# A change to a kernel

A Trainium2 kernel in raw Bass. Each change is traced through the code before it is run; then its result is given, and at the end why.

## The inputs

From the reference program:

~~~python
kernel_name = 'mk_flamingo_gated_d2_seqx_r8_d09d7f'
~~~

The reference program's inputs, by name, type and shape:

~~~text
x: float32 [8, 128, 256]
ctx_2048: float32 [8, 128, 256]
mask_Bx1x2048_fk1: float32 [8, 1, 256]
g_xattn: float32 [2]
g_ffn: float32 [2]
L0_xattn_Wq: float32 [128, 128]
L0_xattn_bq: float32 [128]
L0_xattn_Wk: float32 [128, 128]
L0_xattn_bk: float32 [128]
L0_xattn_Wv: float32 [128, 128]
L0_xattn_bv: float32 [128]
L0_ffn_sim_matrix: float32 [256, 16]
L0_ffn_gates: float32 [16]
L0_ffn_q_proj: float32 [16, 256, 128]
L0_ffn_k_proj: float32 [16, 256, 128]
L0_ffn_v_proj: float32 [16, 256, 128]
L0_ffn_o_proj: float32 [16, 128, 256]
L1_xattn_w: float32 [256]
L1_xattn_u: float32 [256]
L1_ffn_wg: float32 [256, 8]
L1_ffn_W: float32 [8, 256, 256]
L1_ffn_b: float32 [8, 256]
~~~

## The kernel

This version passes the check below. Parts that the changes do not touch are left out, as marked.

~~~python
from contextlib import ExitStack
import concourse.bass as bass
from concourse import mybir
ALU = mybir.AluOpType
ACT = mybir.ActivationFunctionType
AX = mybir.AxisListType
F32 = mybir.dt.float32
F32R = mybir.dt.float32r
U32 = mybir.dt.uint32
P = 128
NH = 16
HD = P // NH
QUADS = NH // 4
# ... lines 14 to 17 left out
def head_of(quad, j):
    return 8 * (quad // 2) + 2 * j + quad % 2
class Tally:
    def __init__(self, sem):
        self.sem, self.n = sem, 0
    def step(self, instruction):
        instruction.then_inc(self.sem, 1)
        self.n += 1
        return self.n
class Bank:
    def __init__(self, psum):
        self.psum, self.reader = psum, None
    def take(self, engine, sem, value):
        if self.reader is not None:
            engine.wait_ge(*self.reader)
        self.reader = (sem, value)
        return self.psum
def flamingo_two_layers(nc, x, ctx, ctxT, mask, maskT, g_xattn, g_ffn, wqT, wkT, wvT, bq, bk, bv, sim, gates,
                        wqkv, wo, wkv_w, wkv_u, wg, w1T, b1, out):
    NB, _, T = x.shape
    CC = T // P
    NE = wqkv.shape[0]
    QKV = wqkv.shape[2]
# ... lines 41 to 45 left out
    with es:
        def sb(name, shape, dt=F32):
            return es.enter_context(nc.sbuf_tensor(name, shape, dt))
        def sem(name):
            return es.enter_context(nc.semaphore(name))
# ... lines 51 to 53 left out
        ctx_b = [sb(f"ctx_b{i}", [P, T]) for i in range(2)]
# ... lines 55 to 66 left out
        ones = sb("ones", [P, P])
        zeros = sb("zeros", [P, P])
        minus_half = sb("minus_half", [P, NE])
# ... lines 70 to 73 left out
        sel_q_hi, sel_q_lo, sel_k_hi, sel_k_lo = (
            arena[:, n * QUADS * P:(n + 1) * QUADS * P].rearrange("p (q n) -> p q n", q=QUADS) for n in range(4))
        sel_aux_q, sel_aux_k = (
            arena[:, (2 + n) * NB * P:(3 + n) * NB * P].rearrange("p (b n) -> p b n", b=NB) for n in range(2))
        q_stack0, q_stack1, q_stack_max, k_stack = (
            arena[:, (4 + n) * QUADS * T:(5 + n) * QUADS * T].rearrange("p (q t) -> p q t", q=QUADS)
            for n in range(4))
        q_stack = [q_stack0, q_stack1]
        sel_max = sb("sel_max", [2 * NH, QUADS, P], F32R)
# ... lines 83 to 86 left out
        aux_q, aux_k = sb("aux_q", [P, T], F32R), sb("aux_k", [P, T], F32R)
        bn6 = sb("bn6", [P, NB, 6])
        mv = sb("mv", [P, NB, 2])
        var_eps, rstd = sb("var_eps", [P, NB]), sb("rstd", [P, NB])
# ... lines 91 to 97 stand in the diff
        max_rows = sb("max_rows", [2 * NH, T], F32R)
        probs = sb("probs", [P, 8, CC, T])
        o_raw = sb("o_raw", [P, 2, T])
        o_den = sb("o_den", [P, CC, 2 * NH // 2])
        o_tok = sb("o_tok", [P, CC, P])
        bn6f, mvf = sb("bn6f", [P, 6]), sb("mvf", [P, 2])
        vef, rstdf = sb("vef", [P, 1]), sb("rstdf", [P, 1])
        xn_f = sb("xn_f", [P, T])
        sq_junk = sb("sq_junk", [P, T])
        nsq, rnorm = sb("nsq", [P, NB]), sb("rnorm", [P, NB])
        xT_hi, xT_lo = (sb(n, [P, NB, CC, P], F32R) for n in ("xT_hi", "xT_lo"))
        simn = sb("simn", [P, CC, NE])
        sim_sq = sb("sim_sq", [P, CC, NE])
        sim_r = sb("sim_r", [P, NE])
        sim_hi, sim_lo = sb("sim_hi", [P, CC, NE], F32R), sb("sim_lo", [P, CC, NE], F32R)
        sgate = sb("sgate", [P, NE])
        lg, gated, pos, fb = (sb(n, [P, NB, NE]) for n in ("lg", "gated", "pos", "fb"))
        top8, topi_f = sb("top8", [P, NB, 8]), sb("topi_f", [P, NB, 8])
        topi = sb("topi", [P, NB, 8], U32)
        inact, gmax, esum, ersum = (sb(n, [P, NB]) for n in ("inact", "gmax", "esum", "ersum"))
        w_e, w_et = sb("w_e", [P, NB, NE]), sb("w_et", [P, NB, NE])
        w_raw, w_hi, w_lo = ([sb(f"{n}{i}", [P, CC, QKV], d) for i in range(2)]
# ... lines 120 to 127 stand in the diff
        scr, pat, patT = sb("scr", [P, P]), sb("pat", [P, P]), sb("patT", [P, P])
        row_m, row_nm, row_s, row_r = (sb(n, [P, 1]) for n in ("row_m", "row_nm", "row_s", "row_r"))
        ao_hi, ao_lo = sb("ao_hi", [P, P], F32R), sb("ao_lo", [P, P], F32R)
        acc_odd = q_f
        w_full, u_full = sb("w_full", [P, CC, P]), sb("u_full", [P, CC, P])
        kn = ctx_b[0]
# ... lines 134 to 146 left out
        nm1, s1, r1 = sb("nm1", [P, 1]), sb("s1", [P, 1]), sb("r1", [P, 1])
        combT = sb("combT", [NE1, P])
        acc1 = k_f
        bank = [es.enter_context(nc.psum_tensor(f"bank{i}", [P, 512], F32)) for i in range(8)]
# ... lines 151 to 157 stand in the diff
        vef_ready, rstd_ready, xn_ready, qk_mm, v_mm = (
            sem(n) for n in ("vef_ready", "rstd_ready", "xn_ready", "qk_mm", "v_mm"))
        kf_ready, qk_split, v_ready, q_mm, k_mm, q_stacked, k_stacked = (
            sem(n) for n in ("kf_ready", "qk_split", "v_ready", "q_mm", "k_mm", "q_stacked", "k_stacked"))
        p1_done, p1_read, negmax_ready, max_T, max_copied, max_mm, q_max_ready = (
            sem(n) for n in ("p1_done", "p1_read", "negmax_ready", "max_T", "max_copied", "max_mm", "q_max_ready"))
        p2_done, exp_done, av_done, o_read, o_T, otok_ready, o_back, x1_ready = (
            sem(n) for n in ("p2_done", "exp_done", "av_done", "o_read", "o_T", "otok_ready", "o_back", "x1_ready"))
        ve2_ready, rstd2_ready, xn2_ready, xn2_T, xT_ready, sq_done = (
            sem(n) for n in ("ve2_ready", "rstd2_ready", "xn2_ready", "xn2_T", "xT_ready", "sq_done"))
        simsq_ready, simsum_mm, simsum_ready, simr_ready, sg_exp = (
            sem(n) for n in ("simsq_ready", "simsum_mm", "simsum_ready", "simr_ready", "sg_exp"))
        routed, nsq_ready, rnorm_ready, gated_ready, exp_w, lg_read = (
            sem(n) for n in ("routed", "nsq_ready", "rnorm_ready", "gated_ready", "exp_w", "lg_read"))
        whi_ready, wlo_ready, shi_ready, slo_ready, moe_mm, moe_read = (
            sem(n) for n in ("whi_ready", "wlo_ready", "shi_ready", "slo_ready", "moe_mm", "moe_read"))
        qk_T, qkT_ready, scored, scr_ready, pat_exp, pat_ready, pat_T, patT_ready, ao_mm, ao_ready = (
            sem(n) for n in ("qk_T", "qkT_ready", "scored", "scr_ready", "pat_exp", "pat_ready", "pat_T",
                             "patT_ready", "ao_mm", "ao_ready"))
        oproj_mm, oproj_read, ve3_ready, rstd3_ready, kn_ready, kn_T, kT_ready = (
            sem(n) for n in ("oproj_mm", "oproj_read", "ve3_ready", "rstd3_ready", "kn_ready", "kn_T", "kT_ready"))
        arg1_ready, e1_ready, arg2_ready, e2_ready, ev_ready, e2v_ready, y_ready, y_T, x3_ready = (
            sem(n) for n in ("arg1_ready", "e1_ready", "arg2_ready", "e2_ready", "ev_ready", "e2v_ready", "y_ready",
                             "y_T", "x3_ready"))
        ve4_ready, rstd4_ready, xn4_ready, xn4_T, x4_split, lg4_mm, nm4_ready, ex4_ready, comb_ready = (
            sem(n) for n in ("ve4_ready", "rstd4_ready", "xn4_ready", "xn4_T", "x4_split", "lg4_mm", "nm4_ready",
                             "ex4_ready", "comb_ready"))
        comb_T, combT_ready, bias_mm, acc4_ready, l1_mm, l1_read, xout_ready, wkv_used = (
            sem(n) for n in ("comb_T", "combT_ready", "bias_mm", "acc4_ready", "l1_mm", "l1_read", "xout_ready",
                             "wkv_used"))
# ... lines 188 to 201 stand in the diff
            if n % 2 == 0:
                k = n // 2
                return (o_hi[:, 2 * k:2 * k + 2, :], o_lo[:, 2 * k:2 * k + 2, :],
                        wo[2 * k:2 * k + 2].rearrange("e h c -> h e c"))
            c, k = divmod(n // 2, NE1 // 2)
# ... lines 207 to 211 left out
        def _(sp):
            def load_side(n):
                sp.dma_start(pairs(s_raw[n % 2][:]), side_part(n)[2]).then_inc(s_in[n % 2], 16)
            def load_expert(e):
                sp.dma_start(w_raw[e % 2][:], wqkv[e].rearrange("(c p) n -> p c n", p=P)).then_inc(w_in[e % 2], 16)
            sp.dma_start(x_sb[:], x.rearrange("b p t -> p b t")).then_inc(ld_x, 16)
            sp.dma_start(ctx_b[0][:], ctx[0]).then_inc(ctx_in[0], 16)
            for dst, src in ((wqT_sb, wqT), (wkT_sb, wkT), (wvT_sb, wvT)):
                sp.dma_start(dst[:], src).then_inc(ld_wts, 16)
            for dst, src in ((bq_sb, bq), (bk_sb, bk), (bv_sb, bv)):
                sp.dma_start(dst[:], src).then_inc(ld_wts, 16)
            sp.wait_ge(consts, 1)
            for s in range(4):
                sp.dma_start(mask8[32 * s:32 * s + NB, :], mask).then_inc(ld_mask8, 16)
            sp.dma_start(mask_bc[:], mask.partition_broadcast(P)).then_inc(ld_mask, 16)
            sp.dma_start(mask_col[:], maskT.rearrange("(c p) b -> p c b", p=P)).then_inc(ld_mask, 16)
            for dst, src in ((gx_sb[:], g_xattn.partition_broadcast(P)), (gf_sb[:], g_ffn.partition_broadcast(P)),
                             (gates_sb[:], gates.partition_broadcast(P)),
                             (sim_sb[:], sim.rearrange("(c p) e -> p c e", p=P))):
                sp.dma_start(dst, src).then_inc(ld_small, 16)
            sp.dma_start(ctx_b[1][:], ctx[1]).then_inc(ctx_in[1], 16)
            for dst, src in ((wg_sb[:], wg.rearrange("(c p) e -> p c e", p=P)), (b1_sb[:], b1),
                             (w_sb[:], wkv_w),
                             (u_sb[:], wkv_u),
                             (ctxT_sb[:], ctxT.rearrange("(c p) b t -> p c b t", p=P))):
                sp.dma_start(dst, src).then_inc(ld_late, 16)
# ... lines 238 to 257 stand in the diff
                load_expert(e)
                sp.wait_ge(shi_ready, e - 1)
                sp.wait_ge(slo_ready, e - 1)
                load_side(e)
            for b in range(NB):
                sp.wait_ge(xout_ready, b + 1)
                sp.dma_start(out[b], x_sb[:, b, :]).then_inc(out_done, 16)
            sp.wait_ge(out_done, 16 * NB)
        @block.gpsimd
        def _(eng):
            g = nc.gpsimd
            made = Tally(consts)
# ... lines 270 to 273 left out
            eng.wait_ge(consts, made.n)
# ... lines 275 to 280 left out
            made.step(g.iota(iota_e[:], pattern=[[1, NE]], base=0, channel_multiplier=0,
                             allow_small_or_imprecise_dtypes=True))
            for i in range(2):
                made.step(g.memset(v_pad[i][:], 0.0))
            eng.wait_ge(consts, made.n)
            for i in range(2):
                by_pair = v_pad[i][:].rearrange("p c (g i) n -> p (c g) i n", i=2)
# ... lines 288 to 294 stand in the diff
            g.tensor_tensor(sim_r[:], sim_sq[:, 0, :], minus_half[:], ALU.pow).then_inc(simr_ready, 1)
            def expert_lo(e):
                eng.wait_ge(w_in[e % 2], 16 * (e // 2 + 1))
                eng.wait_ge(whi_ready, e + 1)
                if e >= 2:
                    eng.wait_ge(moe_mm, NB * (e - 1))
                g.tensor_tensor(w_lo[e % 2][:], w_raw[e % 2][:], w_hi[e % 2][:].bitcast(F32),
                                ALU.subtract).then_inc(wlo_ready, 1)
            def side_lo(n):
                eng.wait_ge(s_in[n % 2], 16 * (n // 2 + 1))
# ... lines 305 to 316 stand in the diff
                if e >= 2:
                    expert_lo(e)
                side_lo(e)
            for _, proj, wkv, last in TAIL:
# ... lines 321 to 329 left out
                if proj is not None:
                    eng.wait_ge(ve3_ready, proj + 1)
                    g.tensor_tensor(rstd[:, 0:1], var_eps[:, 0:1], minus_half[:, 0:1], ALU.pow).then_inc(rstd3_ready, 1)
                if wkv is not None:
                    eng.wait_ge(ve4_ready, wkv + 1)
                    g.tensor_tensor(rstd[:, 1:2], var_eps[:, 1:2], minus_half[:, 0:1], ALU.pow).then_inc(rstd4_ready, 1)
        @block.scalar
        def _(act):
# ... lines 338 to 341 left out
            a.activation(sgate[:], gates_sb[:], ACT.Exp, scale=-1.0).then_inc(sg_exp, 1)
            def expert_hi(e):
                act.wait_ge(w_in[e % 2], 16 * (e // 2 + 1))
                if e >= 2:
                    act.wait_ge(moe_mm, NB * (e - 1))
                a.activation(w_hi[e % 2][:], w_raw[e % 2][:], ACT.Copy).then_inc(whi_ready, 1)
# ... lines 348 to 394 stand in the diff
                if e >= 2:
                    expert_hi(e)
                side_hi(e)
            for att, proj, wkv, last in TAIL:
                if wkv is not None:
# ... lines 400 to 402 left out
                    a.activation(kT[:], bank[6][:, 0:T].rearrange("p (c t) -> p c t", c=CC), ACT.Copy).then_inc(kT_ready, 1)
                if att is not None:
# ... lines 405 to 407 left out
                    a.activation(qkT[:], bank[4][:, 0:2 * P].rearrange("p (c t) -> p c t", c=2),
                                 ACT.Copy).then_inc(qkT_ready, 1)
# ... lines 410 to 430 left out
        def _(eng):
# ... lines 432 to 449 left out
            for t, parts in ((sel_q_hi, (0, 1)), (sel_q_lo, (2,)), (sel_k_hi, (0, 2)), (sel_k_lo, (1,))):
                for quad in range(QUADS):
                    half, odd = divmod(quad, 2)
                    src = ident[:, 64 * half:64 * half + 64].rearrange("p (j n) -> p j n", n=16)[
                        :, :, HD * odd:HD * (odd + 1)]
                    dst = t[:, quad, :].rearrange("p (j n) -> p j n", j=4)
# ... lines 456 to 491 left out
            v.memset(pq[:, :, 0:1], 0.0).then_inc(setup_done, 1)
            def prepare(b):
                if b == 0:
                    eng.wait_ge(rstd_ready, 1)
                else:
                    eng.wait_ge(qk_mm, b)
                v.tensor_scalar(xn[:], x_sb[:, b, :], mv[:, b, 0:1], rstd[:, b:b + 1], ALU.subtract,
                                ALU.mult).then_inc(xn_ready, 1)
            def project(b):
                eng.wait_ge(ld_wts, 96)
                eng.wait_ge(qk_mm, b + 1)
                v.scalar_tensor_tensor(q_f[:], bank[5][:, 0:T], bq_sb[:], mask_bc[:, b, :], ALU.add,
                                       ALU.mult).then_inc(dve, 1)
                d.n += 1
                nq = d.n
                v.scalar_tensor_tensor(k_f[:], bank[5][:, T:2 * T], bk_sb[:], mask_bc[:, b, :], ALU.add,
                                       ALU.mult).then_inc(kf_ready, 1)
                if b >= 1:
                    eng.wait_ge(k_mm, 2 * b)
                eng.wait_ge(dve, nq)
                nq = d.step(v.tensor_copy(q_hi[:], q_f[:]))
                eng.wait_ge(kf_ready, b + 1)
                nk = d.step(v.tensor_copy(k_hi[:], k_f[:]))
                eng.wait_ge(dve, nq)
                d.step(v.tensor_tensor(q_lo[:], q_f[:], q_hi[:].bitcast(F32), ALU.subtract))
                eng.wait_ge(dve, nk)
                v.tensor_tensor(k_lo[:], k_f[:], k_hi[:].bitcast(F32), ALU.subtract).then_inc(qk_split, 1)
            def spread_values(b):
                eng.wait_ge(v_mm, b + 1)
# ... lines 521 to 538 stand in the diff
                    eng.wait_ge(max_T, b)
# ... lines 540 to 555 stand in the diff
                then(v.reciprocal(o_den[:].rearrange("p c (g i) -> p (c g) i", i=2), cols[:, :, 16:18]))
                then(v.tensor_tensor(o_den[:], o_den[:], mask_col[:, :, b:b + 1].to_broadcast([P, CC, NH]), ALU.mult))
                if b >= 1:
                    eng.wait_ge(o_back, b)
                v.tensor_tensor(o_tok[:].rearrange("p c (g i n) -> p (c g) i n", i=2, n=HD),
                                cols[:, :, 0:16].rearrange("p g (i n) -> p g i n", i=2),
                                o_den[:].rearrange("p c (g i) -> p (c g) i", i=2).unsqueeze(3).to_broadcast(
                                    [P, CC * NH // 2, 2, HD]), ALU.mult).then_inc(otok_ready, 1)
            def add_attention(b):
                eng.wait_ge(tanh_done, 2)
                eng.wait_ge(o_back, b + 1)
                v.scalar_tensor_tensor(x_sb[:, b, :], bank[5][:, 0:T], tgx[:, 0:1], x_sb[:, b, :], ALU.mult,
                                       ALU.add).then_inc(x1_ready, 1)
# ... lines 569 to 574 left out
            def normalise_second(b):
# ... lines 576 to 581 left out
            def split_second(b):
                eng.wait_ge(xn2_T, b + 1)
                src = bank[5][:, 0:T].rearrange("p (c n) -> p c n", c=CC)
                then(v.tensor_copy(xT_hi[:, b, :, :], src))
                v.tensor_tensor(xT_lo[:, b, :, :], src, xT_hi[:, b, :, :].bitcast(F32),
                                ALU.subtract).then_inc(xT_ready, 1)
            def other_constants():
                eng.wait_ge(ld_small, 64)
                v.tensor_tensor(sim_sq[:], sim_sb[:], sim_sb[:], ALU.mult).then_inc(simsq_ready, 1)
# ... lines 591 to 600 left out
            def router_sums():
                eng.wait_ge(simsum_mm, 1)
                v.tensor_scalar(sim_sq[:, 0, :], bank[5][:, 0:NE], 1e-24, None, ALU.max).then_inc(simsum_ready, 1)
            def router_columns():
                eng.wait_ge(simr_ready, 1)
# ... lines 606 to 634 stand in the diff
            eng.wait_ge(rnorm_ready, 1)
            eng.wait_ge(routed, 1)
            v.tensor_tensor(lg[:], bank[5][:, 0:NB * NE].rearrange("p (b e) -> p b e", b=NB),
                            rnorm[:].unsqueeze(2).to_broadcast([P, NB, NE]), ALU.mult).then_inc(lg_read, 1)
            eng.wait_ge(lg_read, 1)
            then(v.tensor_tensor(lg[:], lg[:], sgate[:].unsqueeze(1).to_broadcast([P, NB, NE]), ALU.subtract))
# ... lines 641 to 664 left out
            for e in range(NE):
                for b in range(NB):
                    n = NB * e + b
                    eng.wait_ge(moe_mm, n + 1)
                    src = bank[n % 8][:, 0:QKV]
# ... lines 670 to 677 left out
            def output_experts(b, ks):
                for k in ks:
                    n = NE // 2 * b + k
                    eng.wait_ge(oproj_mm, n + 1)
                    src = bank[n % 2]
                    even, odd = w_et[:, b, 2 * k:2 * k + 1], w_et[:, b, 2 * k + 1:2 * k + 2]
# ... lines 684 to 756 left out
            def split_last(b):
                eng.wait_ge(xn4_T, b + 1)
                src = flat(bank[7][:, 0:T])
# ... lines 760 to 777 left out
            def last_experts(b):
# ... lines 779 to 782 left out
                for k in range(NE1 // 2):
                    n = NE1 // 2 * b + k
                    eng.wait_ge(l1_mm, n + 1)
                    src = bank[2 + n % 2]
                    even, odd = comb[:, 2 * k:2 * k + 1], comb[:, 2 * k + 1:2 * k + 2]
# ... lines 788 to 847 left out
        def _(pe):
            banks = [Bank(b) for b in bank]
            stack_uses = [0]
            def stack_bank(b, use, reader, value):
                assert ST_PARITY[(b, use)] == stack_uses[0] % 2
                stack_uses[0] += 1
                return banks[6 + ST_PARITY[(b, use)]].take(pe, reader, value)
            def mm(out_, lhsT, rhs, start, stop):
                return nc.tensor.matmul(out_, lhsT, rhs, start=start, stop=stop)
            def split_product(out_, terms):
                steps = [s for lh, ll, rh, rl in terms for s in ((lh, rh), (lh, rl), (ll, rh))]
                for n, (l, r) in enumerate(steps):
                    last = mm(out_, l, r, n == 0, n == len(steps) - 1)
                return last
            def project(b):
                pe.wait_ge(setup_done, 1)
                pe.wait_ge(xn_ready, b + 1)
                pe.wait_ge(ctx_in[b % 2], 16 * (b // 2 + 1))
                ps = banks[5].take(pe, kf_ready, b + 1)
# ... lines 867 to 913 stand in the diff
                    pe.wait_ge(v_ready, 2 * CC * (b + 1))
                    banks[4].take(pe, o_read, b + 1)
                pe.wait_ge(exp_done, NH * b + 4 * quad + 4)
                for c in range(CC):
                    for j in range(4):
                        last = mm(bank[4][32 * j:32 * j + 32, half * T:(half + 1) * T],
                                  v_pad[b % 2][:, c, head_of(quad, j), :],
                                  probs[:, (4 * quad + j) % 8, c, :], first and c == 0, not first and c == CC - 1)
                last.then_inc(av_done, 1)
            def transpose_maxima(b):
                pe.wait_ge(negmax_ready, b + 1)
                ps = banks[5].take(pe, max_copied, b + 1)
                for c in range(CC):
                    last = nc.tensor.transpose(
# ... lines 928 to 940 stand in the diff
                for c in range(CC):
                    for f in range(2):
                        last = nc.tensor.transpose(ps[:, (2 * c + f) * P:(2 * c + f + 1) * P],
                                                   o_raw[:, f, c * P:(c + 1) * P], ident[:])
                last.then_inc(o_T, 1)
            def transpose_back(b):
                pe.wait_ge(otok_ready, b + 1)
                ps = banks[5].take(pe, x1_ready, b + 1)
                for c in range(CC):
                    last = nc.tensor.transpose(ps[:, c * P:(c + 1) * P], o_tok[:, c, :], ident[:])
                last.then_inc(o_back, 1)
            def transpose_second(b):
                pe.wait_ge(xn2_ready, b + 1)
                ps = banks[5].take(pe, xT_ready, b + 1)
# ... lines 955 to 994 stand in the diff
            for b in range(NB):
                last = split_product(ps[:, b * NE:(b + 1) * NE],
                                     [(xT_hi[:, b, c, :], xT_lo[:, b, c, :], sim_hi[:, c, :], sim_lo[:, c, :])
                                      for c in range(CC)])
            last.then_inc(routed, 1)
            for e in range(NE):
# ... lines 1001 to 1077 left out
_OUT = ((8, 128, 256), "float32")
def kernel(**inputs):
# ... lines 1080 to 1110 left out
    arrays, args = {}, []
    for name, value in laid.items():
        value = _np.ascontiguousarray(value)
        arrays[f"in_{name}_dram"] = value
        args.append(nc.dram_tensor(f"in_{name}_dram", value.shape, _mybir.dt.from_np(value.dtype),
                                   kind="ExternalInput").ap())
    args.append(nc.dram_tensor("out_dram", _OUT[0], _mybir.dt.from_np(_np.dtype(_OUT[1])),
# ... lines 1118 to 1121 left out
~~~

## The check

Each version is built for the chip and then run in the instruction-level simulator with its race detector on. The run must end, and the outputs must be finite and agree with the reference within bounds. A version can fail by a data race, a semaphore race, a deadlock, NaN or inf, wrong values, a read of memory that it has not written, or a refusal by the build. The simulator fills memory that was never written with NaN and refuses most reads of bytes that still belong to an earlier tile.

## Change 1, to the kernel above

~~~diff
--- before.py
+++ after.py
@@ -91,7 +91,7 @@
         xn = sb("xn", [P, T])
         q_f, k_f = sb("q_f", [P, T]), sb("k_f", [P, T])
         q_hi, q_lo, k_hi, k_lo = (sb(n, [P, T], F32R) for n in ("q_hi", "q_lo", "k_hi", "k_lo"))
-        k_pad = [sb(f"k_pad{i}", [P, 4, QUADS, T], F32R) for i in range(2)]
+        k_pad = sb("k_pad", [P, 2 * QUADS, 4, T], F32R)
         v_pad = [sb(f"v_pad{i}", [P, CC, NH, 32]) for i in range(2)]
         mx = sb("mx", [P, CC, NH])
         neg_max = sb("neg_max", [P, CC, 2, NH], F32R)
@@ -120,8 +120,8 @@
                              for n, d in (("w_raw", F32), ("w_hi", F32R), ("w_lo", F32R)))
         s_raw = [sb(f"s_raw{i}", [P, 2 * T]) for i in range(2)]
         qkv = probs[:].rearrange("p s c t -> p (s c t)")[:, 0:NB * QKV].rearrange("p (b n) -> p b n", b=NB)
-        o_hi = k_pad[0][:].rearrange("p j q t -> p (j q) t")
-        o_lo = k_pad[1][:].rearrange("p j q t -> p (j q) t")
+        o_hi, o_lo = (k_pad[:, n * QUADS:(n + 1) * QUADS].rearrange("p q j t -> p (q j) t")
+                      for n in range(2))
         w1_hi, w1_lo = (arena[:, n * CC * NE1 * T:(n + 1) * CC * NE1 * T].rearrange("p (c e t) -> p c e t", c=CC, e=NE1)
                         for n in range(2))
         qkT = sb("qkT", [P, 2, P])
@@ -151,7 +151,7 @@
         ld_x, ld_mask, ld_mask8, ld_wts, ld_small, ld_late = (
             sem(n) for n in ("ld_x", "ld_mask", "ld_mask8", "ld_wts", "ld_small", "ld_late"))
         ctx_in = [sem("ctx_in0"), sem("ctx_in1")]
-        kpad_in = sem("kpad_in")
+        kpad_in = [sem("kpad_in0"), sem("kpad_in1")]
         w_in, s_in = [sem("w_in0"), sem("w_in1")], [sem("s_in0"), sem("s_in1")]
         out_done = sem("out_done")
         consts, dve, setup_done, tanh_done = sem("consts"), sem("dve"), sem("setup_done"), sem("tanh_done")
@@ -188,14 +188,24 @@
         block = es.enter_context(nc.Block())
         def valid(*batches):
             return tuple(b if 0 <= b < NB else None for b in batches)
-        ATTENTION = [valid(i + 2, i + 1, i, i - 1) for i in range(-2, NB + 1)]
+        PEAK_LEAD = 21
+        NORMALISE, PROJECT, SPLIT = -39, -38, -37
+        STACK = (-34, -33, -32, -31)
+        NEGATE, MAX_T, MAX_ROWS = -5, -4, (-2, 0)
+        VALUES_MM, VALUES_SPREAD = -14, -13
+        VALUE_PRODUCTS = (5, 9, 13, 17)
+        HEADS_OUT, HEADS_T, HEADS_NORM, HEADS_BACK, ADD = 18, 19, 20, 22, 23
+        NORMALISE2, SECOND_T, SPLIT2 = 28, 30, 31
+        TICKS = range(NORMALISE, NH * (NB - 1) + SPLIT2 + 1)
+        def at(t, offset, work, *args):
+            b, rest = divmod(t - offset, NH)
+            if rest == 0 and 0 <= b < NB:
+                work(b, *args)
         TAIL = [valid(i, i - 1, i - 2, i - 3) for i in range(NB + 3)]
         ST_PARITY = {}
-        for prep, peak, _, _ in ATTENTION:
-            for use in ([(prep, u) for u in range(1, 5)] if prep is not None else []) + (
-                    [(peak + 1, u) for u in (5, 6)] if peak is not None else []) + (
-                    [(prep, 0)] if prep is not None else []):
-                ST_PARITY[use] = len(ST_PARITY) % 2
+        for t in TICKS:
+            for use, offset in [*enumerate(STACK + MAX_ROWS), (6, VALUES_MM)]:
+                at(t, offset, lambda b, u: ST_PARITY.setdefault((b, u), len(ST_PARITY) % 2), use)
         def st_bank(b, use):
             return bank[6 + ST_PARITY[(b, use)]][:]
         def side_part(n):
@@ -238,20 +248,20 @@
             for n in range(2):
                 load_expert(n)
                 load_side(n)
-            for prep, _, _, _ in ATTENTION:
-                if prep is None:
-                    continue
-                sp.wait_ge(k_stacked, 2 * (prep + 1))
-                if prep >= 2:
-                    sp.wait_ge(p2_done, NH * (prep - 1))
-                else:
-                    sp.wait_ge(setup_done, 1)
-                for j in range(4):
-                    sp.dma_start(k_pad[prep % 2][32 * j:32 * j + 32, j, :, :].bitcast(F32),
-                                 k_stack[32 * j:32 * j + 32, :, :].bitcast(F32)).then_inc(kpad_in, 16)
-                if prep + 2 < NB:
-                    sp.wait_ge(v_mm, prep + 1)
-                    sp.dma_start(ctx_b[prep % 2][:], ctx[prep + 2]).then_inc(ctx_in[prep % 2], 16)
+            for b in range(NB):
+                for quad in range(QUADS):
+                    n = QUADS * b + quad
+                    sp.wait_ge(k_stacked, 2 * b + quad // 2 + 1)
+                    if n >= 8:
+                        sp.wait_ge(p2_done, 4 * (n - 7))
+                    else:
+                        sp.wait_ge(setup_done, 1)
+                    for j in range(4):
+                        sp.dma_start(k_pad[32 * j:32 * j + 32, n % 8, j, :].bitcast(F32),
+                                     k_stack[32 * j:32 * j + 32, quad, :].bitcast(F32)).then_inc(kpad_in[n % 2], 16)
+                if b + 2 < NB:
+                    sp.wait_ge(v_mm, b + 1)
+                    sp.dma_start(ctx_b[b % 2][:], ctx[b + 2]).then_inc(ctx_in[b % 2], 16)
             for e in range(2, NE):
                 sp.wait_ge(whi_ready, e - 1)
                 sp.wait_ge(wlo_ready, e - 1)
@@ -288,7 +298,7 @@
                 for k in range(2):
                     made.step(g.memset(by_pair[:, :, k, 16 + k:17 + k], 1.0))
             for i in range(2):
-                made.step(g.memset(k_pad[i][:].bitcast(F32), 0.0))
+                made.step(g.memset(k_pad[:, QUADS * i:QUADS * (i + 1)].bitcast(F32), 0.0))
             eng.wait_ge(vef_ready, 1)
             g.tensor_tensor(rstd[:], var_eps[:], minus_half[:, 0:NB], ALU.pow).then_inc(rstd_ready, 1)
             eng.wait_ge(simsum_ready, 1)
@@ -305,12 +315,11 @@
                 eng.wait_ge(shi_ready, n + 1)
                 hi, lo, _ = side_part(n)
                 g.tensor_tensor(lo, pairs(s_raw[n % 2][:]), hi.bitcast(F32), ALU.subtract).then_inc(slo_ready, 1)
-            for prep, peak, main, fin in ATTENTION:
-                if fin is not None:
-                    eng.wait_ge(ve2_ready, fin + 1)
-                    g.tensor_tensor(rstdf[:], vef[:], minus_half[:, 0:1], ALU.pow).then_inc(rstd2_ready, 1)
-                if main in (1, 2):
-                    expert_lo(main - 1)
+            for e in range(2):
+                expert_lo(e)
+            for b in range(NB):
+                eng.wait_ge(ve2_ready, b + 1)
+                g.tensor_tensor(rstdf[:], vef[:], minus_half[:, 0:1], ALU.pow).then_inc(rstd2_ready, 1)
             eng.wait_ge(nsq_ready, 1)
             g.tensor_tensor(rnorm[:], nsq[:], minus_half[:, 0:NB], ALU.pow).then_inc(rnorm_ready, 1)
             for e in range(NE):
@@ -348,47 +357,46 @@
             def side_hi(n):
                 act.wait_ge(s_in[n % 2], 16 * (n // 2 + 1))
                 a.activation(side_part(n)[0], pairs(s_raw[n % 2][:]), ACT.Copy).then_inc(shi_ready, 1)
-            def exponentials(b, quad):
-                if 4 * b + quad >= 2:
-                    act.wait_ge(av_done, 4 * b + quad - 1)
-                for j in range(4):
-                    n = NH * b + 4 * quad + j
-                    act.wait_ge(p2_done, n + 1)
-                    a.activation(probs[:, n % 8, :, :], bank[2 + n % 2][:].rearrange("p (c t) -> p c t", c=CC),
-                                 ACT.Exp).then_inc(exp_done, 1)
-            def stack_copies(b, which):
-                done, stacked = (q_mm, q_stacked) if which == 0 else (k_mm, k_stacked)
-                dst = q_stack[b % 2] if which == 0 else k_stack
-                if which == 0 and b >= 2:
+            def exponential(n):
+                if n % 4 == 0 and n >= 8:
+                    act.wait_ge(av_done, n // 4 - 1)
+                act.wait_ge(p2_done, n + 1)
+                a.activation(probs[:, n % 8, :, :], bank[2 + n % 2][:].rearrange("p (c t) -> p c t", c=CC),
+                             ACT.Exp).then_inc(exp_done, 1)
+            def stack_copy(b, use):
+                half = use % 2
+                done, stacked, dst = ((q_mm, q_stacked, q_stack[b % 2]) if use < 2 else (k_mm, k_stacked, k_stack))
+                if use == 0 and b >= 2:
                     act.wait_ge(q_max_ready, 2 * (b - 1))
-                if which == 1 and b >= 1:
-                    act.wait_ge(kpad_in, 64 * b)
-                for half in range(2):
-                    act.wait_ge(done, 2 * b + half + 1)
-                    a.activation(dst[:, 2 * half:2 * half + 2, :],
-                                 st_bank(b, 1 + 2 * which + half).rearrange("p (q t) -> p q t", q=2),
-                                 ACT.Copy).then_inc(stacked, 1)
-            for prep, peak, main, fin in ATTENTION:
-                if fin is not None:
-                    act.wait_ge(av_done, 4 * (fin + 1))
-                    if fin >= 1:
-                        act.wait_ge(o_T, fin)
-                    a.activation(o_raw[:], bank[4][:].rearrange("p (f t) -> p f t", f=2), ACT.Copy).then_inc(o_read, 1)
-                for quad in range(QUADS):
-                    if main is not None:
-                        exponentials(main, quad)
-                    if prep is not None and quad in (1, 2):
-                        stack_copies(prep, quad - 1)
-                if fin is not None:
-                    act.wait_ge(xn2_ready, fin + 1)
-                    a.activation(sq_junk[:], xn_f[:], ACT.Square, accum_out=nsq[:, fin:fin + 1]).then_inc(sq_done, 1)
-                if peak is not None:
-                    act.wait_ge(max_T, peak + 1)
-                    if peak >= 1:
-                        act.wait_ge(max_mm, 2 * peak)
-                    a.activation(max_rows[:], bank[5][0:2 * NH, 0:T], ACT.Copy).then_inc(max_copied, 1)
-                if main in (0, 1):
-                    expert_hi(main)
+                if use >= 2 and b >= 1:
+                    for odd in range(2):
+                        act.wait_ge(kpad_in[odd], 64 * (2 * (b - 1) + half + 1))
+                act.wait_ge(done, 2 * b + half + 1)
+                a.activation(dst[:, 2 * half:2 * half + 2, :],
+                             st_bank(b, use).rearrange("p (q t) -> p q t", q=2), ACT.Copy).then_inc(stacked, 1)
+            def heads_out(b):
+                act.wait_ge(av_done, 4 * (b + 1))
+                if b >= 1:
+                    act.wait_ge(o_T, b)
+                a.activation(o_raw[:], bank[4][:].rearrange("p (f t) -> p f t", f=2), ACT.Copy).then_inc(o_read, 1)
+            def copy_maxima(b):
+                act.wait_ge(max_T, b + 1)
+                if b >= 1:
+                    act.wait_ge(max_mm, 2 * b)
+                a.activation(max_rows[:], bank[5][0:2 * NH, 0:T], ACT.Copy).then_inc(max_copied, 1)
+            def square_second(b):
+                act.wait_ge(xn2_ready, b + 1)
+                a.activation(sq_junk[:], xn_f[:], ACT.Square, accum_out=nsq[:, b:b + 1]).then_inc(sq_done, 1)
+            for t in TICKS:
+                if 0 <= t < NH * NB:
+                    exponential(t)
+                for use, offset in enumerate(STACK):
+                    at(t, offset, stack_copy, use)
+                at(t, MAX_T, copy_maxima)
+                at(t, HEADS_OUT, heads_out)
+                at(t, NORMALISE2 + 1, square_second)
+                if t in (6, 8):
+                    expert_hi(t // 2 - 3)
             act.wait_ge(gated_ready, 1)
             a.activation(w_e[:], gated[:], ACT.Exp).then_inc(exp_w, 1)
             for e in range(NE):
@@ -521,18 +529,16 @@
                 if b >= 2:
                     eng.wait_ge(av_done, 4 * (b - 1))
                 vp = v_pad[b % 2][:].rearrange("p c (g i) n -> p c g i n", i=2)
-                src = st_bank(b, 0)[:, 0:CC * P].rearrange("p (c g i n) -> p c g i n", c=CC, i=2, n=HD)
+                src = st_bank(b, 6)[:, 0:CC * P].rearrange("p (c g i n) -> p c g i n", c=CC, i=2, n=HD)
                 for c in range(CC):
                     for i in range(2):
                         v.tensor_scalar(vp[:, c, :, i, HD * i:HD * (i + 1)], src[:, c, :, i, :],
                                         mask_col[:, c, b:b + 1], None, ALU.mult).then_inc(v_ready, 1)
-            def maxima(b, quad):
-                for j in range(4):
-                    n = NH * b + 4 * quad + j
-                    h = head_of(quad, j)
-                    eng.wait_ge(p1_done, n + 1)
-                    v.tensor_reduce(mx[:, :, h], bank[n % 2][:].rearrange("p (c s) -> p c s", c=CC), axis=AX.X,
-                                    op=ALU.max).then_inc(p1_read, 1)
+            def maxima(n):
+                h = head_of(n % NH // 4, n % 4)
+                eng.wait_ge(p1_done, n + 1)
+                v.tensor_reduce(mx[:, :, h], bank[n % 2][:].rearrange("p (c s) -> p c s", c=CC), axis=AX.X,
+                                op=ALU.max).then_inc(p1_read, 1)
             def negate_maxima(b):
                 eng.wait_ge(p1_read, NH * (b + 1))
                 if b >= 1:
@@ -540,16 +546,14 @@
                 then(v.tensor_scalar(neg_max[:, :, 0, :], mx[:], -1.0, None, ALU.mult))
                 v.scalar_tensor_tensor(neg_max[:, :, 1, :], mx[:], -1.0, neg_max[:, :, 0, :].bitcast(F32), ALU.mult,
                                        ALU.subtract).then_inc(negmax_ready, 1)
-            def add_maxima(b):
-                if b >= 1:
-                    eng.wait_ge(p2_done, NH * b)
+            def add_maxima(b, half):
+                if b >= 1:
+                    eng.wait_ge(p2_done, NH * (b - 1) + 8 * (half + 1))
                 eng.wait_ge(q_stacked, 2 * (b + 1))
-                for half in range(2):
-                    eng.wait_ge(max_mm, 2 * b + half + 1)
-                    s = slice(2 * half, 2 * half + 2)
-                    v.tensor_tensor(q_stack_max[:, s, :],
-                                    st_bank(b + 1, 5 + half).rearrange("p (q t) -> p q t", q=2),
-                                    q_stack[b % 2][:, s, :].bitcast(F32), ALU.add).then_inc(q_max_ready, 1)
+                eng.wait_ge(max_mm, 2 * b + half + 1)
+                s = slice(2 * half, 2 * half + 2)
+                v.tensor_tensor(q_stack_max[:, s, :], st_bank(b, 4 + half).rearrange("p (q t) -> p q t", q=2),
+                                q_stack[b % 2][:, s, :].bitcast(F32), ALU.add).then_inc(q_max_ready, 1)
             def normalise_heads(b):
                 eng.wait_ge(o_T, b + 1)
                 cols = bank[5][:].rearrange("p (g n) -> p g n", n=32)
@@ -606,29 +610,24 @@
                 then(v.tensor_tensor(simn[:], sim_sb[:], sim_r[:].unsqueeze(1).to_broadcast([P, CC, NE]), ALU.mult))
                 then(v.tensor_copy(sim_hi[:], simn[:]))
                 v.tensor_tensor(sim_lo[:], simn[:], sim_hi[:].bitcast(F32), ALU.subtract).then_inc(simsum_ready, 1)
-            for prep, peak, main, fin in ATTENTION:
-                if prep is not None:
-                    prepare(prep)
-                for quad in range(QUADS):
-                    if peak is not None:
-                        maxima(peak, quad)
-                    if quad == 0 and prep is not None:
-                        project(prep)
-                    if fin is not None:
-                        if quad < 3:
-                            (normalise_heads, add_attention, normalise_second)[quad](fin)
-                if peak is not None:
-                    negate_maxima(peak)
-                if fin is not None:
-                    split_second(fin)
-                if peak is not None:
-                    add_maxima(peak)
-                if prep is not None:
-                    spread_values(prep)
-                if main == 0:
+            for t in TICKS:
+                if 0 <= t + PEAK_LEAD < NH * NB:
+                    maxima(t + PEAK_LEAD)
+                at(t, NORMALISE, prepare)
+                at(t, SPLIT, project)
+                at(t, NEGATE, negate_maxima)
+                for half, offset in enumerate(MAX_ROWS):
+                    at(t, offset + 1, add_maxima, half)
+                at(t, VALUES_SPREAD, spread_values)
+                at(t, HEADS_NORM, normalise_heads)
+                at(t, ADD, add_attention)
+                at(t, NORMALISE2, normalise_second)
+                at(t, SPLIT2, split_second)
+                if t == 2:
                     other_constants()
+                if t == 5:
                     router_sums()
-                if main == 1:
+                if t == 10:
                     router_columns()
             eng.wait_ge(sq_done, NB)
             v.tensor_scalar(nsq[:], nsq[:], 1e-24, None, ALU.max).then_inc(nsq_ready, 1)
@@ -867,47 +866,46 @@
                 mm(ps[:, 0:T], wqT_sb[:], xn[:], True, True)
                 mm(ps[:, T:2 * T], wkT_sb[:], ctx_b[b % 2][:], True, True).then_inc(qk_mm, 1)
             def project_values(b):
-                ps = stack_bank(b, 0, v_ready, 2 * CC * (b + 1))
+                ps = stack_bank(b, 6, v_ready, 2 * CC * (b + 1))
                 for c in range(CC):
                     mm(ps[:, c * P:(c + 1) * P], ctx_b[b % 2][:, c * P:(c + 1) * P], wvT_sb[:], True, False)
                     last = mm(ps[:, c * P:(c + 1) * P], ones[0:1, :], bv_sb[:], False, True)
                 last.then_inc(v_mm, 1)
-            def stack(b, which):
-                if b == 0:
-                    pe.wait_ge(setup_done, 1)
-                pe.wait_ge(qk_split, b + 1)
+            def stack(b, use):
+                if use == 0:
+                    pe.wait_ge(qk_split, b + 1)
                 hi, lo, s_hi, s_lo, aux, s_aux, done, stacked = (
-                    (q_hi, q_lo, sel_q_hi, sel_q_lo, aux_q, sel_aux_q, q_mm, q_stacked) if which == 0 else
+                    (q_hi, q_lo, sel_q_hi, sel_q_lo, aux_q, sel_aux_q, q_mm, q_stacked) if use < 2 else
                     (k_hi, k_lo, sel_k_hi, sel_k_lo, aux_k, sel_aux_k, k_mm, k_stacked))
-                for half in range(2):
-                    ps = stack_bank(b, 1 + 2 * which + half, stacked, 2 * b + half + 1)
-                    for n in range(2):
-                        quad, cols = 2 * half + n, slice(n * T, (n + 1) * T)
-                        mm(ps[:, cols], s_hi[:, quad, :], hi[:], True, False)
-                        mm(ps[:, cols], s_lo[:, quad, :], lo[:], False, False)
-                        last = mm(ps[:, cols], s_aux[:, b, :], aux[:], False, True)
-                    last.then_inc(done, 1)
-            def scores_for_maxima(b, quad):
-                if quad == 0:
+                half = use % 2
+                ps = stack_bank(b, use, stacked, 2 * b + half + 1)
+                for n in range(2):
+                    quad, cols = 2 * half + n, slice(n * T, (n + 1) * T)
+                    mm(ps[:, cols], s_hi[:, quad, :], hi[:], True, False)
+                    mm(ps[:, cols], s_lo[:, quad, :], lo[:], False, False)
+                    last = mm(ps[:, cols], s_aux[:, b, :], aux[:], False, True)
+                last.then_inc(done, 1)
+            def scores_for_maxima(n):
+                b, quad, j = n // NH, n % NH // 4, n % 4
+                if n % NH == 0:
                     pe.wait_ge(q_stacked, 2 * (b + 1))
-                    pe.wait_ge(kpad_in, 64 * (b + 1))
-                for j in range(4):
-                    n = NH * b + 4 * quad + j
-                    ps = banks[n % 2].take(pe, p1_read, n + 1)
-                    for c in range(CC):
-                        last = mm(ps[:, c * T:(c + 1) * T], q_stack[b % 2][:, quad, c * P:(c + 1) * P],
-                                  k_pad[b % 2][:, j, quad, :], True, True)
-                    last.then_inc(p1_done, 1)
-            def scores_transposed(b, quad):
-                if quad == 0:
-                    pe.wait_ge(q_max_ready, 2 * (b + 1))
-                for j in range(4):
-                    n = NH * b + 4 * quad + j
-                    ps = banks[2 + n % 2].take(pe, exp_done, n + 1)
-                    for c in range(CC):
-                        last = mm(ps[:, c * T:(c + 1) * T], k_pad[b % 2][:, j, quad, c * P:(c + 1) * P],
-                                  q_stack_max[:, quad, :], True, True)
-                    last.then_inc(p2_done, 1)
+                if j == 0:
+                    q = QUADS * b + quad
+                    pe.wait_ge(kpad_in[q % 2], 64 * (q // 2 + 1))
+                ps = banks[n % 2].take(pe, p1_read, n + 1)
+                for c in range(CC):
+                    last = mm(ps[:, c * T:(c + 1) * T], q_stack[b % 2][:, quad, c * P:(c + 1) * P],
+                              k_pad[:, n // 4 % 8, j, :], True, True)
+                last.then_inc(p1_done, 1)
+            def scores_transposed(n):
+                b, quad, j = n // NH, n % NH // 4, n % 4
+                if n % 8 == 0:
+                    pe.wait_ge(q_max_ready, n // 8 + 1)
+                ps = banks[2 + n % 2].take(pe, exp_done, n + 1)
+                for c in range(CC):
+                    last = mm(ps[:, c * T:(c + 1) * T], k_pad[:, n // 4 % 8, j, c * P:(c + 1) * P],
+                              q_stack_max[:, quad, :], True, True)
+                last.then_inc(p2_done, 1)
             def values(b, quad):
                 half, first = quad // 2, quad % 2 == 0
                 if quad == 0:
@@ -928,13 +926,12 @@
                         ps[0:2 * NH, c * P:(c + 1) * P],
                         neg_max[:, c, :, :].rearrange("p k h -> p (k h)").bitcast(F32), ident[:])
                 last.then_inc(max_T, 1)
-            def maxima_rows(b):
+            def maxima_rows(b, half):
                 pe.wait_ge(max_copied, b + 1)
-                for half in range(2):
-                    ps = stack_bank(b + 1, 5 + half, q_max_ready, 2 * b + half + 1)
-                    for n in range(2):
-                        last = mm(ps[:, n * T:(n + 1) * T], sel_max[:, 2 * half + n, :], max_rows[:], True, True)
-                    last.then_inc(max_mm, 1)
+                ps = stack_bank(b, 4 + half, q_max_ready, 2 * b + half + 1)
+                for n in range(2):
+                    last = mm(ps[:, n * T:(n + 1) * T], sel_max[:, 2 * half + n, :], max_rows[:], True, True)
+                last.then_inc(max_mm, 1)
             def transpose_heads(b):
                 pe.wait_ge(o_read, b + 1)
                 ps = banks[5].take(pe, otok_ready, b + 1)
@@ -955,40 +952,29 @@
                 for c in range(CC):
                     last = nc.tensor.transpose(ps[:, c * P:(c + 1) * P], xn_f[:, c * P:(c + 1) * P], ident[:])
                 last.then_inc(xn2_T, 1)
-            for prep, peak, main, fin in ATTENTION:
-                for quad in range(QUADS):
-                    if peak is not None:
-                        scores_for_maxima(peak, quad)
-                    if main is not None:
-                        scores_transposed(main, quad)
-                        if quad:
-                            values(main, quad - 1)
-                    if prep is not None:
-                        if quad == 0:
-                            project(prep)
-                        elif quad < 3:
-                            stack(prep, quad - 1)
-                    if fin is not None:
-                        if quad == 0:
-                            transpose_heads(fin)
-                        elif quad == 1:
-                            transpose_back(fin)
-                        elif quad == 3:
-                            transpose_second(fin)
-                if peak is not None:
-                    transpose_maxima(peak)
-                if main is not None:
-                    values(main, 3)
-                if peak is not None:
-                    maxima_rows(peak)
-                if prep is not None:
-                    project_values(prep)
-                if main == 0:
-                    pe.wait_ge(simsq_ready, 1)
-                    ps = banks[5].take(pe, simsum_ready, 1)
-                    for c in range(CC):
-                        last = mm(ps[:, 0:NE], ones[:], sim_sq[:, c, :], c == 0, c == CC - 1)
-                    last.then_inc(simsum_mm, 1)
+            def router_columns():
+                pe.wait_ge(simsq_ready, 1)
+                ps = banks[5].take(pe, simsum_ready, 1)
+                for c in range(CC):
+                    last = mm(ps[:, 0:NE], ones[:], sim_sq[:, c, :], c == 0, c == CC - 1)
+                last.then_inc(simsum_mm, 1)
+            for t in TICKS:
+                if 0 <= t + PEAK_LEAD < NH * NB:
+                    scores_for_maxima(t + PEAK_LEAD)
+                if 0 <= t < NH * NB:
+                    scores_transposed(t)
+                for quad, offset in enumerate(VALUE_PRODUCTS):
+                    at(t, offset, values, quad)
+                at(t, PROJECT, project)
+                at(t, MAX_T, transpose_maxima)
+                for use, offset in [*enumerate(STACK + MAX_ROWS), (6, VALUES_MM)]:
+                    at(t, offset, project_values if use == 6 else maxima_rows if use > 3 else stack,
+                       *(() if use == 6 else (use - 4,) if use > 3 else (use,)))
+                at(t, HEADS_T, transpose_heads)
+                at(t, HEADS_BACK, transpose_back)
+                at(t, SECOND_T, transpose_second)
+                if t == 4:
+                    router_columns()
             pe.wait_ge(xT_ready, NB)
             pe.wait_ge(simsum_ready, 2)
             ps = banks[5].take(pe, lg_read, 1)
~~~

### Trace

1. Hunks in order.
 - `k_pad`: two `[P, 4, QUADS, T]` tensors become one `[P, 2*QUADS, 4, T]`; same bytes.
 - `o_hi`, `o_lo` become views of its slots 0-3 and 4-7.
 - `kpad_in` becomes two semaphores, by parity of the quad number.
 - `ATTENTION` becomes `TICKS` with offsets and `at`; `ST_PARITY` is renumbered over banks 6 and 7.
 - SP: k_pad loads per quad.
 - GpSimd: memsets by halves; `expert_lo(0)`, `expert_lo(1)` move ahead of all `rstd2_ready` work.
 - Scalar: `exponential`, `stack_copy`, `heads_out`, `copy_maxima`, `square_second`, with `expert_hi` at ticks 6 and 8.
 - Vector: `maxima(n)`, `add_maxima(b, half)`, values from use 6, new order.
 - TensorE: the same split; bank 5 is shared by many uses.

2. Shapes. T is 256, NB 8, NH 16, QUADS 4, and CC 2. The slice `k_pad[:, 0:4]` is [P, 4, 4, 256]; `"p q j t -> p (q j) t"` merges contiguous dims into 16 rows, as before. The DMA destination `k_pad[32j:32j+32, n % 8, j, :]` is [32, 256], and `k_stack[32j:.., quad, :]` is [32, 256]. The matmul operand `k_pad[:, slot, j, :]` is [128, 256]. Legal.

3. Are the zeros in k_pad present before a read? The memsets increment `consts` through `made.step`; `setup_done` is waited by SP for n < 8, as it was. Each DMA writes only rows 32j of block j, so the zeros persist on reuse. The memsets cover slots 0-3 and 4-7. What orders `setup_done` after the memsets lies in the left-out lines of the vector block, and the number of increments that these memsets make on `consts` is unchanged at two. Closed so far as printed.

4. kpad_in counts. Quad n adds 4 x 16 = 64 to `kpad_in[n % 2]`. The PE waits for `64 * (q // 2 + 1)`: for q = 0, 64 on parity 0. Could quad 2's DMAs fill the count before quad 0's have all landed? For n = 2, SP waits `k_stacked >= 2b + 2`, which is half 1. Half 1's stack copy for b = 0 has no wait on kpad_in. So quads 0 and 2 can both be in flight on `kpad_in[0]`. The Trainium skill's DMA page warns exactly that two DMAs in flight sharing one semaphore can meet an intermediate wait with the later one's increments. Here the 64 could be mixed from quads 0 and 2.

5. Does something else hold quad 2 back? SP's waits for n = 2 are `k_stacked >= 2` and `setup_done >= 1` only. The producer is `stack_copy(b, 3)` on scalar, tick offset -31, after use 2 at -32. The consumer of quad 0 is `scores_for_maxima(0)` at t = -21, which first waits `kpad_in[0] >= 64`. In PE order, `stack(0, 3)` (t = -31) precedes that wait, so nothing makes quad 2's issue wait on the PE having passed the 64. Half 1's k_stacked depends on `k_mm >= 2`, which comes before the tick -21 work. Thus quad 2's issue is not ordered after the wait for 64.

6. Could the scalar engine's wait order it? `stack_copy` with `use >= 2 and b >= 1` waits both parities at `64 * (2(b-1) + half + 1)`. For b = 1, use 2: 64 on each, meaning quads 0 and 1. This too is an intermediate value, while quads 2 and 3 of batch 0 (total 128) may be outstanding. SP issues quads 0, 1, 2 and 3 back to back when k_stacked reaches 2. For b = 0 no wait on p2_done or on a DMA completion stands between quads 0 and 2. The `ctx_b` wait on `v_mm` comes after quad 3.

7. Does the former code share that pattern? It had one semaphore with waits at 64(b+1) per batch. Batch b+1's `k_stacked` copies waited `kpad_in >= 64 * b` on scalar before stacking, so batch b+1's DMAs were issued only after batch b had fully landed. The earlier waits were therefore at totals with nothing later in flight. The new parity split gives quads 0 and 1 separate semaphores, but not quads 0 and 2. Was it meant that half 1 lag half 0? The lag is one scalar tick, and no wait implements it.

8. Is a wait that different increments can meet judged by the simulator here? Within a group, four DMAs share 64 and the order does not matter, as all four must land. Across quads 0 and 2, eight DMAs of 16 run towards a wait at 64. The Trainium skill says completion is not FIFO per issuing engine. Each of these covers 32 partitions, so k = 16 engines. The wait at 64 can be met by increments from quad 2, so the value does not identify which finished. That is a semaphore race in the check's terms, and a data race on k_pad slot 0 follows from it.

9. Other places, briefly. SP reuse: n = 8 waits `p2_done >= 4`, which is the four heads of quad 0. The maxima read of slot 0 for quad 0 is at n = 0..3, issued by the PE earlier than `scores_transposed(0..3)`, and matmuls complete in order. Closed by `sp.wait_ge(p2_done, 4 * (n - 7))`.

10. Deadlock of slots? For quad n = 4b+q, the read for maxima is 21 ticks ahead, so at t the PE needs quad (t+21)//4, about 5 quads ahead; loading it needs p2_done of quad n-8. For n = 8, `scores_for_maxima(32)` is at t = 11, and p2 heads 0-3 were issued at t = 0..3. Closed. For the stack copies, `stack_copy(b, 2)` runs at tick 16b-32; for b = 2 that is t = 0, waiting 64 x 3 on both, quads 4 and 5, below the reuse limit. Use 3 waits for quads 6 and 7, n < 8, available. For b = 3 at t = 16, quads 8 and 9 need p2_done 8, met by t = 7. Closed.

11. `add_maxima(b, half)`: half 0 is written at 16b-1, waiting `p2_done >= 16(b-1)+8`; the quads 0 and 1 columns are last read by head 16(b-1)+7. Half 1 at 16b+1 waits 16b, heads 16b-1. The PE waits `q_max_ready >= n//8 + 1` at n % 8 == 0: half 0 before head 16b, half 1 before 16b+8. Closed. `q_stack` reuse: use 0 for b = 2 waits `q_max_ready >= 2`, after both adds of batch 0. The maxima matmuls that read q_stack precede these through max_T. Closed.

12. Bank 5 order within one PE pass, modulo 16: PROJECT 10, MAX_T 12, HEADS_T 3, HEADS_BACK 6, SECOND_T 14. Each `take` waits for the former reader. Router use at t = 4 follows HEADS_T's residue, whose first use is t = 19. Vector `router_sums` at 5 waits simsum_mm. Closed. Offsets in `ST_PARITY` run in the same order as the PE loop, and its assert checks this.

13. Weighing. Buffers, deadlock and bank order close. The fault is `kpad_in[n % 2]`: quads 0 and 2 of batch 0 may be in flight together, while `pe.wait_ge(kpad_in[q % 2], 64 * (q // 2 + 1))` and the scalar wait take the intermediate 64. It holds on any schedule that lets both issue before the first has landed, unless the spacing of one copy counts, which no semaphore provides. The forecast is a semaphore race, with a pass possible only if the detector accepts the timing actually met.

Verdict before the run: it fails with a semaphore race (chance of passing: 30 in 100).

### Result

The version failed with a semaphore race.

~~~text
SemaphoreRace: SP (I-95) increments semaphore 108:kpad_in0 from 64 to 80 and is not ordered after PE (I-3858)'s wait for it >= 64, which can be met by SP (I-83) (incremented it to 16), SP (I-84) (incremented it to 32), SP (I-85) (incremented it to 48), SP (I-86) (incremented it to 64) and also by SP (I-84) (incremented it to 32), SP (I-85) (incremented it to 48), SP (I-86) (incremented it to 64) and this update: on hardware the wait may pass after either.
~~~

## Trying a fix

Steps 4 to 6 found it: SP (I-95), quad 2's first DMA, raises kpad_in0 from 64 to 80, unordered with PE (I-3858)'s wait for quad 0's 64. One semaphore per quad position cures this. The patch also mends two hazards in the tick offsets, described in the forecast.

~~~diff
--- before.py
+++ after.py
@@ -152,5 +152,5 @@
             sem(n) for n in ("ld_x", "ld_mask", "ld_mask8", "ld_wts", "ld_small", "ld_late"))
         ctx_in = [sem("ctx_in0"), sem("ctx_in1")]
-        kpad_in = [sem("kpad_in0"), sem("kpad_in1")]
+        kpad_in = [sem(f"kpad_in{i}") for i in range(QUADS)]
         w_in, s_in = [sem("w_in0"), sem("w_in1")], [sem("s_in0"), sem("s_in1")]
         out_done = sem("out_done")
@@ -191,6 +191,6 @@
         PEAK_LEAD = 21
         NORMALISE, PROJECT, SPLIT = -39, -38, -37
-        STACK = (-34, -33, -32, -31)
-        NEGATE, MAX_T, MAX_ROWS = -5, -4, (-2, 0)
+        STACK = (-31, -30, -29, -28)
+        NEGATE, MAX_T, MAX_ROWS = -6, -4, (-2, 0)
         VALUES_MM, VALUES_SPREAD = -14, -13
         VALUE_PRODUCTS = (5, 9, 13, 17)
@@ -259,5 +259,5 @@
                     for j in range(4):
                         sp.dma_start(k_pad[32 * j:32 * j + 32, n % 8, j, :].bitcast(F32),
-                                     k_stack[32 * j:32 * j + 32, quad, :].bitcast(F32)).then_inc(kpad_in[n % 2], 16)
+                                     k_stack[32 * j:32 * j + 32, quad, :].bitcast(F32)).then_inc(kpad_in[quad], 16)
                 if b + 2 < NB:
                     sp.wait_ge(v_mm, b + 1)
@@ -371,5 +371,5 @@
                 if use >= 2 and b >= 1:
                     for odd in range(2):
-                        act.wait_ge(kpad_in[odd], 64 * (2 * (b - 1) + half + 1))
+                        act.wait_ge(kpad_in[2 * half + odd], 64 * b)
                 act.wait_ge(done, 2 * b + half + 1)
                 a.activation(dst[:, 2 * half:2 * half + 2, :],
@@ -537,4 +537,6 @@
             def maxima(n):
                 h = head_of(n % NH // 4, n % 4)
+                if n >= NH and n % NH == 0:
+                    eng.wait_ge(negmax_ready, n // NH)
                 eng.wait_ge(p1_done, n + 1)
                 v.tensor_reduce(mx[:, :, h], bank[n % 2][:].rearrange("p (c s) -> p c s", c=CC), axis=AX.X,
@@ -891,6 +893,5 @@
                     pe.wait_ge(q_stacked, 2 * (b + 1))
                 if j == 0:
-                    q = QUADS * b + quad
-                    pe.wait_ge(kpad_in[q % 2], 64 * (q // 2 + 1))
+                    pe.wait_ge(kpad_in[quad], 64 * (b + 1))
                 ps = banks[n % 2].take(pe, p1_read, n + 1)
                 for c in range(CC):
~~~

Each next-batch load now follows the scalar wait for that semaphore's whole 64 * b. Two hidden faults go too: stack_copy(2, 0) awaited q_max_ready 2, whose maxima_rows(0, 1) sat behind stack(2, 1) on PE, a deadlock; and maxima(16b + 16) overwrote mx before negate_maxima(b) read it. STACK now follows the second MAX_ROWS, and NEGATE precedes the overwrite. Two more semaphores should fit. Left-out waits remain the risk. Chance of passing: 80 in 100.

The patched version passed the check.

The run confirms the semaphore cure, though the patched version was not run on a chip. The deadlock and the overwrite of `mx` never appeared in a message, so the changes of `STACK` and `NEGATE` and the `negmax_ready` wait rest on the code and were not tested alone. Loads per quad remain; stacking gives up three ticks of its lead over the scores.

## Why change 1 failed

The rule is in the message, and the Trainium skill's DMA page gives the same one: in-flight DMAs sharing a semaphore can meet a wait early. A chip is harmed too, since PE could read rows of slot 0 that have not landed. An increment outside a wait's count is safe when it is ordered after the wait or after the increments that it counted. The earlier kernel's single semaphore had the second order: scalar's `act.wait_ge(kpad_in, 64 * b)` stood before the next batch's copies.

The code shows two further rules, which no message tested. A copy that waits for a sum must not hold a bank that PE has to take, in its own order, before or for the sum's own matmuls. A statistic must be read before the next batch overwrites it.

The trace in hindsight. Steps 4, 5 and 8 decided it, and the message confirms them for the PE wait. The scalar wait of step 6 has the same fault by the code, but the message does not name it.

Step 6, "SP issues quads 0, 1, 2 and 3 back to back when k_stacked reaches 2": quads 0 and 1 need only `k_stacked` 1; quads 2 and 3 need 2. The finding does not change.

Step 7, "Batch b+1's `k_stacked` copies waited `kpad_in >= 64 * b`": that is 64(b+1).

Step 13, "deadlock and bank order close": false. Step 11's wait does prevent the `q_stack` overwrite, but the step did not see that the same wait deadlocks. By `ST_PARITY`, uses (2, 0) and (2, 1) take one bank, with (0, 4) on the other between them. `stack(2, 1)` at t = -1 waits `q_stacked` 5, whose copy waits `q_max_ready` 2, which needs `maxima_rows(0, 1)`, later on PE at t = 0. That is a cycle by the code; no run showed it. The patched version has `STACK` from -31, so `stack(2, 0)` comes at t = 1, after `maxima_rows(0, 1)`.

Step 13 is false on buffers too: at t = 16b - 5 `maxima` wrote `mx` for head 16(b+1) before `negate_maxima(b)` read it. The patched version negates at 16b - 6.

To carry over. When a load is split into smaller DMAs on rotating semaphores, check for each intermediate wait that the next user's increments are ordered after the wait or after the increments it counts. When work moves to ticks, follow every wait round the engines for a cycle.
